# A change to a kernel

A Trainium2 kernel in raw Bass. Each change is traced through the code before it is run; then its result is given, and at the end why.

## The inputs

The reference program's inputs, by name, type and shape:

~~~text
x: float32 [4, 1024, 256]
ctx_768: float32 [4, 77, 192]
mask_BxS2_bk0: bool [4, 77]
L0_xattn_ln_x_g: float32 [192]
L0_xattn_ln_x_b: float32 [192]
L0_xattn_ln_l_g: float32 [256]
L0_xattn_ln_l_b: float32 [256]
L0_xattn_qn_g: float32 [64]
L0_xattn_kn_g: float32 [64]
L0_xattn_Wq: float32 [256, 256]
L0_xattn_Wkv: float32 [512, 192]
L0_xattn_Wlkv: float32 [512, 256]
L0_xattn_Wo: float32 [256, 256]
L0_xattn_bo: float32 [256]
L0_ffn_gate_w: float32 [64, 256]
L0_ffn_gate_bias: float32 [64]
L0_ffn_w_gate: float32 [64, 256, 128]
L0_ffn_w_up: float32 [64, 256, 128]
L0_ffn_w_down: float32 [64, 128, 256]
~~~

## The kernel

This version passes the check below. Parts that the changes do not touch are left out, as marked.

~~~python
from contextlib import ExitStack
import numpy as np
import concourse.bass as bass
from concourse import mybir
F32 = mybir.dt.float32
F32R = mybir.dt.float32r
BF16 = mybir.dt.bfloat16
U32 = mybir.dt.uint32
I32 = mybir.dt.int32
U8 = mybir.dt.uint8
ALU = mybir.AluOpType
ACT = mybir.ActivationFunctionType
AX = mybir.AxisListType
P = 128
B, S, D = 4, 1024, 256
NCTX, DCTX = 77, 192
H, DH = 4, 64
PR = H // 2
TPB = S // P
QT = 4
QW = QT * P
NKT = TPB + 1
NCP = NCTX + 1
NK = S + NCP
VW = DH + 1
VP = 3 * DH
NSC = 3
E, TOPK, G, TG, CAP = 64, 8, 8, 4, 256
EG = E // G
I = 128
ROUTE_SCALE = 2.5
NTOK = B * S
DUMP = CAP
ROW = D + 1 + E
LN_EPS = 1e-5
RMS_EPS = 1e-8
BIG = 1e30
MAGIC = 0x5F3759DF
SIDE = 3
RING = 8
JOIN_PARTS = 8
W_FREE = (16, 22, 39)
W_BUFS = W_FREE[-1]
NPR = 3
KEY_PAIRS = (NKT + 1) // 2
NORMED = {(B - 1, 1): ((0, 2), (2, 4))}
CHOSEN = {}
def key_order(b):
    return (0, 1, 2, 3, 4, 5, 6, 7, TPB) if b == 0 else (4, 5, 6, 7, 0, 1, 2, 3, TPB)
COST = {"z": {"act": 0.6}, "ln_turn": {"pe": 0.25, "act": 0.95}, "qk": {"pe": 1.75, "act": 1.2},
# ... lines 51 to 61 left out
SCORES, VALUES, COPIES = {"pe": 0.95, "act": 1.2}, {"pe": 1.75}, {"act": 2.4}
SLOT = 2.4
STATS_PIECES = 9
CHOICE = ("gates", "group_sums", "groups", "mask_groups", "bar_groups", "best", "replace", "chosen",
          "count", "pos", "slots", "slot_ids", "weights", "scale_weights")
CHOICE_TIME = {"gates": 0.9, "group_sums": 2.2, "groups": 0.85, "mask_groups": 1.4, "bar_groups": 0.45,
               "best": 0.75, "replace": 1.2, "chosen": 0.45, "count": 0.9, "pos": 0.9, "slots": 1.4, "slot_ids": 0.4,
               "weights": 1.2, "scale_weights": 0.65}
ENGINES = ("pe", "act", "dve", "pool", "sp")
UNITS = {"ln_turn": (1, "act"), "qk": (1, "act"), "v": (1, "act"), "q_turn": (1, "act"), "k_turn": (1, "act"),
         "max": (2, "dve"), "max_ctx": (1, "dve"), "qb": (2, "act"), "proj": (1, "dve"), "hn_turn": (1, "act"),
         "logits": (1, "act"), "pos": (1, "dve")}
PATIENCE = 0.3
FILLS = 4
HALF_SCATTERS = 16 * QT * TOPK
PHASE = 2 * NKT * PR
KEY_PACE = 4
ROOM = 1
START = -60
class Plan:
    def __init__(self):
        self.tasks, self.steps, self.blocks = [], [], []
        self.slots, self.load, self.at, self.newest, self.last_scatter = {}, {}, {}, {}, 0
        order = [(b, x, pr) for b in range(B) for x in range(2) for pr in range(PR)]
        n_slots = PHASE * 2 * B
        for g in range(n_slots):
# ... lines 88 to 91 left out
        self.maxima((0, 0, 0), START, -3)
        for n, blk in enumerate(order[1:]):
            self.scales(order[n], 2 * NKT * (n + 1))
        self.put(("residual", 0, 0), 0)
        for b in range(B):
# ... lines 97 to 106 left out
        for g in range(START, 0):
            for t in self.slots.get(g, ()):
                self.add(*t)
        self.add("scores", *order[0], 0)
        for g in range(n_slots):
            n, kt = g // 2, g // 2 % NKT
            if g % 2 == 0 and n + 1 < NKT * len(order):
                self.add("scores", *order[(n + 1) // NKT], (n + 1) % NKT)
            if g % 2:
# ... lines 116 to 124 left out
        rows_made = [self.row_tasks(B - 1, 1, *tiles) for tiles in NORMED[(B - 1, 1)]]
# ... lines 126 to 131 left out
    def fill(self, g, cost):
        for e, c in cost.items():
            at = g
            while c > 0:
                have = self.load.get((e, at), 0.0)
                part = min(c, max(SLOT - have, 0.0))
                self.load[(e, at)] = have + part
                c -= part
                at += 1
    def put(self, t, first, after=(), room=ROOM):
        first = max([first, self.newest.get(t[0], first)] + [self.at[k] + hop for k, hop in after])
        cost = COST[t[0]]
        def over(g):
            return max([0.0] + [self.load.get((e, g), 0.0) + c - SLOT for e, c in cost.items()])
        g = min(range(first, first + room + 1), key=over)
        self.slots.setdefault(g, []).append(t)
        for e, c in cost.items():
            self.load[(e, g)] = self.load.get((e, g), 0.0) + c
        self.at[t] = self.newest[t[0]] = g
        return g
    def chain(self, tasks, first, after=(), pace=0):
        for n, t in enumerate(tasks):
            self.put(t, first + int(pace * n), after)
            after = [(t, 0 if n + 1 < len(tasks) and set(COST[tasks[n + 1][0]]) == set(COST[t[0]]) else 1)]
        return after
    def scales(self, blk, first):
        self.chain([("scale", *blk, q) for q in range(2)], first + 1, pace=2)
    def stats(self, b, first):
        self.put(("x_next", b), first, [(("z", b - 1, TPB), 1)])
        self.chain([("stats", b, n) for n in range(STATS_PIECES)], first, [(("x_next", b), 4)])
    def keys(self, b, first, free, pace):
        begin = max(first, self.at[("stats", b, STATS_PIECES - 1)] + 1 if b else first)
        for pair in range(KEY_PAIRS):
# ... lines 165 to 193 left out
        after = [(("neg", *self.last_blk), 1)] if first > 0 else []
# ... lines 195 to 215 left out
    def add(self, kind, *args):
        if kind == "scores":
            self.steps.append(args)
            if args[3] == 0:
                self.blocks.append(args[:3])
        self.tasks.append((kind, *args))
    def row_tasks(self, b, x, q0, q1):
        out = [("proj", b, x, t) for t in range(q0, q1)]
        out += [("hn_scale", b, x, n, q0, q1) for n in range(4)]
        out += [("hn", b, x, t) for t in range(q0, q1)]
        for t in range(q0, q1):
            out.append(("hn_turn", b, x, t))
            if t > q0:
                out.append(("logits", b, x, t - 1))
        return out + [("logits", b, x, q1 - 1)]
    def route_tasks(self, b, x):
        out = [t for tiles in NORMED.get((b, x), ((0, QT),)) for t in self.row_tasks(b, x, *tiles)]
        last = out.index(("hn", b, x, QT - 1))
        out[last + 1:last + 1] = [("store", b, x), ("residual", b, 1) if x == 0 else ("residual", b + 1, 0)]
        for part in CHOSEN.get((b, x), ((0, QT),)):
            out += [(kind, b, x, *part) for kind in CHOICE]
        return out
    def normed_with(self, b, x, q):
        return next(k for k in NORMED.get((b, x), ((0, QT),)) if k[0] <= q < k[1])
    def needs(self, t):
        kind = t[0]
        def made(b, j, each=NKT, of=1):
            return each * b + key_order(b).index(j) // of
        def tile_at(at):
            return at // NKT, key_order(at // NKT)[at % NKT]
        if kind in ("z", "ln_turn", "qk", "v", "q_turn", "k_turn"):
# ... lines 247 to 316 left out
        elif kind in ("max", "max_ctx"):
# ... lines 318 to 365 left out
        elif kind in CHOICE:
# ... lines 367 to 409 left out
        elif kind == "o_copy":
            n = self.block_no[t[1:]]
            done = [("values", *t[1:], NKT - 1, "pe")]
            if n:
                done += [("scale", *self.blocks[n - 1], q, "dve") for q in range(2)]
                if t[3] == 0:
                    done.append(("proj", *self.blocks[n - 1][:2], QT - 1, "pe"))
            yield "act", 2.4, done
            if t[2:] == (1, 1) or t[1:] == (B - 1, 0, PR - 1):
                yield "sp", 0.3, [("values", *t[1:], NKT - 1, "pe")]
        elif kind == "scale":
            yield "dve", 2.35, [("o_copy", *t[1:4], "act")]
    def normed(self, at):
        b, pair = at // KEY_PAIRS, at % KEY_PAIRS
        return ("norm_q" if pair < KEY_PAIRS - 1 else "norm", b, pair, "pool")
    def schedule(self):
        tasks = self.tasks
        self.block_no = {k: n for n, k in enumerate(self.blocks)}
        self.step_no = {k: n for n, k in enumerate(self.steps)}
        turns = [t for t in tasks if t[0] == "hn_turn"]
        self.rank = {t: n for n, t in enumerate(turns)}
        self.logits = [t for t in tasks if t[0] == "logits"]
        chosen = [t[1:] for t in tasks if t[0] == CHOICE[0]]
# ... lines 433 to 435 left out
        for n, t in enumerate(tasks):
            parts = list(self.needs(t))
            for e, time, done in parts:
                if e == "pe" and t[0] in UNITS:
                    done = done + [(*k, -time) for other, _, need in parts if other == UNITS[t[0]][1] for k in need
                                   if k != (*t, "pe") and type(k[-1]) is str]
                queues[e].setdefault(t[0], []).append((n, t, time, done))
        for e in ENGINES:
            for k in queues[e].values():
                k.reverse()
        end, free = {("stats", 0, STATS_PIECES - 1, "dve"): 16.5}, dict.fromkeys(ENGINES, 0.0)
        self.order = {e: [] for e in ENGINES}
        banks = [None] * SIDE
        filled = 0
        self.units = []
        def ready(e, n, t, time, done):
            at = free[e]
            for k in done:
                late = 0.06
                if type(k[-1]) is float:
                    k, late = k[:-1], k[-1]
                if k not in end:
                    return None
                at = max(at, end[k] + late)
            if e == "pe" and t[0] in UNITS:
                for i in range(UNITS[t[0]][0]):
                    last = banks[(filled + i) % SIDE]
                    if last:
                        if last not in end:
                            return None
                        at = max(at, end[last] + 0.06)
            return at
        best = {}
        while any(queues[e] for e in ENGINES):
            for e in ENGINES:
                if e in best:
                    continue
                can = [(ready(e, *k[-1]), k[-1]) for k in queues[e].values()]
                can = [k for k in can if k[0] is not None]
                if can:
                    soon = min(k[0] for k in can)
                    best[e] = min((k for k in can if k[0] <= soon + PATIENCE), key=lambda k: k[1][0])
            e = min(best, key=lambda k: best[k][0])
            at, (n, t, time, done) = best[e]
            queues[e][t[0]].pop()
            if not queues[e][t[0]]:
                del queues[e][t[0]]
            free[e] = end[(*t, e)] = at + time
            self.order[e].append(t)
            if e == "pe" and t[0] in UNITS:
                count, by = UNITS[t[0]]
                for i in range(count):
                    banks[filled % SIDE] = (*t, by)
                    filled += 1
                self.units += [t] if count == 1 else [(*t, i) for i in range(count)]
            best = {}
        self.end = end
def build(nc, a, out):
    with ExitStack() as ctx:
        def sem(name):
            return ctx.enter_context(nc.semaphore(name))
        slot_rows = nc.dram_tensor("slot_rows", [E * CAP, ROW], F32).ap()
        odd_sum = nc.dram_tensor("odd_sum", [NTOK + DUMP, D], F32).ap()
        names = ["x_loaded", "ctx_loaded", "wqkv_in", "wkvx_in", "qk_g_in", "misc_in", "mask_loaded", "mask_made",
                 "const_made", "empty_made", "pads_made", "filled", "vec_step", "pool_step", "stats_done", "z_made", "unit_full",
                 "emptied_act", "emptied_vec", "squares_summed", "rs_made", "normed", "hi_made", "lo_made", "ql_made",
                 "kb_copied0", "kb_copied1", "neg_made", "scores_full", "probs_made", "values_done",
                 "o_copied", "o_scaled", "xres_loaded", "xres_based", "x2_stored", "hn_scaled", "hn_made", "sel_made",
                 "slots_made", "rows_made", "scattered0", "scattered1",
                 *[f"w_early{n}" for n in range(3)], *[f"w_loaded{n}" for n in range(W_BUFS)],
                 *[f"x_in{n}" for n in range(RING)], "rows_turned", "turned_copied", "gate_up", "silu_made", "h_made",
                 "y_full", "y_made", "added0", "added1", "joined"]
        program(nc, a, out, slot_rows, odd_sum, {n: sem(n) for n in names}, ctx)
def rsqrt(v, link, x, shifted, y, t, pieces=range(4)):
    if 0 in pieces:
        link(v.tensor_scalar(shifted, x.bitcast(U32), 1, None, ALU.logical_shift_right))
        link(v.tensor_scalar(y.bitcast(I32), shifted, -1.0, float(MAGIC), ALU.mult, ALU.add))
    for n in pieces:
        if n > 0:
            link(v.scalar_tensor_tensor(t, y, -0.5, y, ALU.mult, ALU.mult))
            link(v.tensor_tensor(t, t, x, ALU.mult))
            link(v.scalar_tensor_tensor(y, t, 1.5, y, ALU.add, ALU.mult))
def layernorm_stats(v, link, s, m, b, piece):
    eps_v, scale, scale2, half, shifted = (m[n] for n in ("st_v", "ln_s", "st_r", "st_t", "st_i"))
    mean, var = m["mv"][:, :, 0], m["mv"][:, :, 1]
    lat = slice(0, TPB)
    if piece < 3:
        if piece == 0:
            v.wait_ge(s["x_loaded"], 16 * (b + 1))
            v.wait_ge(s["ctx_loaded"], 16 * (b + 1))
        for j in range(3 * piece, 3 * piece + 3):
            src = m["xin"][:, j, :] if j < TPB else m["xctx"][:]
            rj = P if j < TPB else NCTX
            i = v.bn_stats(m["bn"][0:rj, j, :], src)
        link(i)
    elif piece == 3:
        for j in range(NKT):
            rj = P if j < TPB else NCTX
            i = v.bn_aggr(m["mv"][0:rj, j, :], m["bn"][0:rj, j, :])
        link(i)
    elif piece == 4:
        link(v.tensor_scalar(eps_v[:], var, LN_EPS, None, ALU.add))
        rsqrt(v, link, eps_v[:], shifted[:], scale[:], half[:], (0, 1))
    elif piece == 5:
        rsqrt(v, link, eps_v[:], shifted[:], scale[:], half[:], (2, 3))
    elif piece == 6:
        link(v.tensor_tensor(eps_v[:, lat], scale[:, lat], scale[:, lat], ALU.mult))
        link(v.tensor_tensor(eps_v[:, lat], eps_v[:, lat], var[:, lat], ALU.mult))
        link(v.tensor_scalar(eps_v[:, lat], eps_v[:, lat], LN_EPS, None, ALU.add))
        rsqrt(v, link, eps_v[:, lat], shifted[:, lat], scale2[:, lat], half[:, lat], (0,))
    elif piece == 7:
        rsqrt(v, link, eps_v[:, lat], shifted[:, lat], scale2[:, lat], half[:, lat], (1, 2))
    else:
        rsqrt(v, link, eps_v[:, lat], shifted[:, lat], scale2[:, lat], half[:, lat], (3,))
        link(v.tensor_tensor(scale[:, lat], scale[:, lat], scale2[:, lat], ALU.mult))
        v.scalar_tensor_tensor(m["ln_nb"][:], mean, -1.0, scale[:], ALU.mult, ALU.mult).then_inc(s["stats_done"], 1)
def program(nc, a, out, slot_rows, odd_sum, s, ctx):
    def sb(name, shape, dt=F32):
        return ctx.enter_context(nc.sbuf_tensor(name, shape, dt))
    with ExitStack() as first:
        def sb_first(name, shape, dt=F32):
            return first.enter_context(nc.sbuf_tensor(name, shape, dt))
        pool_mem = sb_first("pool", [P, PR * NKT * VP + TPB * D + 4 * 2 * D])
        K = [sb_first("K0", [P, H, NK], F32R), sb_first("K1", [P, H, NK], F32R)]
        Q0, Q1 = sb_first("Q0", [P, H, QW], F32R), [sb_first("Q1a", [P, H, QW], F32R), sb_first("Q1b", [P, H, QW], F32R)]
        QL0 = sb_first("QL0", [P, H, QT, VW], F32R)
# ... lines 562 to 571 left out
        wkvx = sb_first("wkvx_s", [DCTX // 2, 2, 2 * D])
        rows = [sb_first("rows0", [P, QT, ROW]), sb_first("rows1", [P, QT, ROW])]
        reused = (pool_mem, *K, Q0, *Q1, QL0, *QL1, V1, probs, oT, xres, sq, st, Kb, *qbT, wqkv, wkvx, *rows)
        sizes = [int(np.prod(k.shape[1:])) for k in reused]
    (pool_2, K0_2, K1_2, Q0_2, Q1a_2, Q1b_2, QL0_2, QL1a_2, QL1b_2, V1_2, probs_2, oT_2, xres_2, sq_2, st_2,
     Kb_2, qbT0_2, qbT1_2, wqkv_2, wkvx_2, rows0_2, rows1_2) = (
# ... lines 578 to 585 left out
    gam = sb("gam", [P, H, DH])
    ident = sb("ident", [P, P])
    tri = sb("tri", [P, P], BF16)
    ones = sb("ones_b", [P, P], BF16)
# ... lines 590 to 593 left out
    V = [pool_mem[:, 0:x_at].rearrange("p (g t d) -> p g t d", g=PR, t=NKT), V1[:]]
# ... lines 595 to 619 left out
    hi4, lo4 = (rep[:, :, k:k + 32].rearrange("p q (g e) -> p q g e", g=G) for k in (0, 32))
    hi2, lo2, mid2 = (key[:, :, k:k + 16].rearrange("p q (g e) -> p q g e", g=G) for k in (0, 16, 32))
    hi1, lo1, mid1 = (sel[:, :, k:k + 8].rearrange("p q (g e) -> p q g e", g=G) for k in (0, 8, 16))
    gs, pen = (sb(n, [P, QT, G]) for n in ("gs", "pen"))
    gm8, v8, k8, adj = (sb(n, [P, QT, 8]) for n in ("gm8", "v8", "k8", "adj"))
    g4, gr = sb("g4", [P, QT, 8]), sb("gr", [P, QT, 8])
    selb = sb("selb", [P, QT, E], BF16)
    carry = sb("carry", [P, QT + 1, E], BF16)
    wden = sb("wden", [P, QT])
    slot_idx = [sb("slot_idx0", [P, QT, 8], U32), sb("slot_idx1", [P, QT, 8], U32)]
    ps_s = ctx.enter_context(nc.psum_tensor("ps_s", [P, NSC, QW], F32))
    ps_o = ctx.enter_context(nc.psum_tensor("ps_o", [P, 2, QW], F32))
    ps_u = ctx.enter_context(nc.psum_tensor("ps_u", [P, SIDE, 512], F32))
    m = locals()
    def parts(t, count, size):
        return [t[:, size * n:size * (n + 1)] for n in range(count)]
    w_at = parts(pool_2, 8, 3 * D) + parts(K0_2, 5, 3 * D) + parts(Q1a_2, 2, 3 * D) + parts(QL1a_2, 1, 3 * D)
    w_at += parts(Q0_2, 2, 3 * D) + parts(QL0_2, 1, 3 * D) + parts(sq_2, 1, 3 * D) + parts(st_2, 2, 3 * D)
    w_at += parts(K1_2, 5, 3 * D) + parts(Kb_2, 5, 3 * D) + parts(probs_2, 4, 3 * D) + parts(Q1b_2, 2, 3 * D)
# ... lines 639 to 644 left out
    silu, hid = parts(xres_2, 4, CAP)[0:2], parts(xres_2, 4, CAP)[2:4]
    row_ids = sb("row_ids", [P, RING, 2], U32)
    ps_x, ps_g, ps_y = (k.rearrange("p b (t q) -> p b t q", t=2) for k in (ps_s[:, 0:2], ps_u[:, 0:2], ps_o[:, 0:2]))
    slots_dram = slot_rows.rearrange("(e p t) r -> e p t r", p=P, t=2)
    plan = Plan()
    units, steps, blocks = plan.units, plan.steps, plan.blocks
    unit_no = {u: i for i, u in enumerate(units)}
    step_no = {u: i for i, u in enumerate(steps)}
    block_no = {u: i for i, u in enumerate(blocks)}
    logit_units = [u for u in units if u[0] == "logits"]
    turn_units = [u for u in units if u[0] == "hn_turn"]
    pos_units = [u for u in units if u[0] == "pos"]
    scaled_no = {(t[4], *t[1:3]): n for n, t in enumerate(t for t in plan.tasks if t[0] == "hn_scale" and t[3] == 3)}
    part_no = {(*u[1:3], q): n for n, u in enumerate(pos_units) for q in range(u[3], u[4])}
    def owner(u):
        return "vec" if UNITS[u[0]][1] == "dve" else "act"
    emptied = [0] * len(units)
    for e in ("act", "dve"):
        n = 0
        for t in plan.order[e]:
            if t[0] in UNITS and UNITS[t[0]][1] == e:
                for u in [t] if UNITS[t[0]][0] == 1 else [(*t, i) for i in range(2)]:
                    n += 1
                    emptied[unit_no[u]] = n
    def bank(u):
        return ps_u[:, unit_no[u] % SIDE, :]
    def wait_full(eng, u):
        eng.wait_ge(s["unit_full"], unit_no[u] + 1)
    def wait_empty(eng, u):
        eng.wait_ge(s["emptied_" + owner(u)], emptied[unit_no[u]])
    def wait_block(eng, blk):
        eng.wait_ge(s["values_done"], NKT * (block_no[blk] + 1))
    def rows_of(j):
        return P if j < TPB else NCTX
    def queries(b, x):
        return (Q0, QL0) if x == 0 else (Q1[b % 2], QL1[b % 2])
    quarters = st[:].rearrange("p c a (g e) d -> p (c a g) (e d)", e=2).rearrange("p k (f d) -> p k f d", f=4)
    def raw_pairs(at):
        return raw[:, at % 2].rearrange("p c a (g e) d -> p (c a g) e d", e=2)
    def made(b, j, each=NKT, of=1):
        return each * b + key_order(b).index(j) // of
    def of_tiles(pair):
        return slice(0, 4 * PR) if pair < KEY_PAIRS - 1 else slice(2 * PR, 3 * PR)
    def ql_count(at):
        return (KEY_PAIRS - 1) * (at // KEY_PAIRS) + min(at % KEY_PAIRS + 1, KEY_PAIRS - 1)
    def keys_of(pair):
        return slice(2 * PR, of_tiles(pair).stop)
    def norms(r, at, pair):
        flat = r[:, at % 2].rearrange("p c a h -> p (c a h)")
        return flat if pair < KEY_PAIRS - 1 else flat[:, 2 * H:3 * H]
# ... lines 695 to 697 left out
    with ExitStack() as inner, nc.Block() as block:
        inner.enter_context(nc.allow_non_contiguous_dma(reason="small constants"))
        @block.sync
        def _(sp):
            def fill_slots(half):
                mine = slice(half * E // 2, (half + 1) * E // 2)
                sp.dma_start(slot_rows.rearrange("(e p t) r -> p e (t r)", p=P, t=2)[:, mine, :],
                             empty.rearrange("p t r -> p (t r)").unsqueeze(1).to_broadcast([P, E // 2, 2 * ROW])
                             ).then_inc(s["filled"], 16)
            def copy_kb(b, pr):
                for h in range(2 * pr, 2 * pr + 2):
                    high = slice(0, DH) if h % 2 == 0 else slice(DH, 2 * DH)
                    sp.dma_start(Kb[0:DH, h, 0:NK].bitcast(F32), K[b % 2][high, h, :].bitcast(F32)
                                 ).then_inc(s[f"kb_copied{pr}"], 16)
            sp.dma_start(xin, x_dram[0]).then_inc(s["x_loaded"], 16)
            sp.dma_start(xctx[:], a["ctx"][0]).then_inc(s["ctx_loaded"], 16)
            for dst, src in ((ln_g, a["ln_g"]), (ln_b, a["ln_b"]), (wqkv, a["wqkv"])):
                sp.dma_start(dst[:], src).then_inc(s["wqkv_in"], 16)
            sp.dma_start(qk_g[:], a["qk_g"].to_broadcast([P, 2 * DH])).then_inc(s["qk_g_in"], 16)
            for dst, src in ((lx_g, a["lx_g"]), (lx_b, a["lx_b"]), (wkvx, a["wkvx"])):
                sp.dma_start(dst[:], src).then_inc(s["wkvx_in"], 16)
            sp.dma_start(mask_u8[:], a["mask_col"].rearrange("b n o -> n (b o)")).then_inc(s["mask_loaded"], 16)
            sp.dma_start(mask_row8[:], a["mask_row"].rearrange("b o n -> o b n")).then_inc(s["mask_loaded"], 16)
            sp.dma_start(bo[:], a["bo"].to_broadcast([P, D])).then_inc(s["misc_in"], 16)
            sp.dma_start(gate_bias[:], a["gate_bias"].to_broadcast([P, E])).then_inc(s["misc_in"], 16)
            sp.dma_start(wo[:], a["wo"]).then_inc(s["misc_in"], 16)
            sp.dma_start(gate[:], a["gate"]).then_inc(s["misc_in"], 16)
            sp.wait_ge(s["empty_made"], 1)
            fill_slots(0)
            for t in plan.order["sp"]:
                kind = t[0]
                if kind == "kv_done":
                    b = t[1]
                    wait_empty(sp, ("k_turn", b, NKT - 1))
                    if b:
                        wait_block(sp, (b - 1, 1, 0))
                    copy_kb(b, 0)
                    if b == 0:
                        copy_kb(0, 1)
                        fill_slots(1)
                        sp.dma_start(out[NTOK:NTOK + DUMP, :].rearrange("(p t) d -> p t d", t=2),
                                     rows[1][:, 0:2, 0:D]).then_inc(s["filled"], 16)
                        sp.dma_start(odd_sum.rearrange("(p t) d -> p t d", p=P),
                                     rows[1][:, 0:1, 0:D].to_broadcast([P, (NTOK + DUMP) // P, D])
                                     ).then_inc(s["filled"], 16)
                elif kind == "o_copy" and t[2:] == (1, 1):
                    b = t[1]
                    if b + 1 < B:
                        wait_block(sp, t[1:])
                        copy_kb(b + 1, 1)
                    if b == B - 2:
                        sp.wait_ge(s["z_made"], NKT * B)
                        sp.wait_ge(s["lo_made"], KEY_PAIRS * B)
                        sp.wait_ge(s["ql_made"], (KEY_PAIRS - 1) * B)
                        for e in range(W_FREE[0]):
                            sp.dma_start(w_at[e], a["wexp"][e]).then_inc(s["w_early0"], 16)
                elif kind == "o_copy" and t[1:] == (B - 1, 0, PR - 1):
                    wait_block(sp, t[1:])
                    sp.wait_ge(s["squares_summed"], NKT * B)
# ... lines 757 to 769 left out
                elif kind == "x_next":
                    b = t[1]
                    sp.wait_ge(s["z_made"], NKT * b)
                    sp.dma_start(xin, x_dram[b]).then_inc(s["x_loaded"], 16)
                    sp.dma_start(xctx[:], a["ctx"][b]).then_inc(s["ctx_loaded"], 16)
            wait_block(sp, (B - 1, 1, PR - 1))
            for e in range(W_FREE[1], W_FREE[2]):
                sp.dma_start(w_at[e], a["wexp"][e]).then_inc(s["w_early2"], 16)
            def load_rows(e):
                sp.dma_start(xr[e % RING], slots_dram[e]).then_inc(s[f"x_in{e % RING}"], 16)
            for x in range(2):
                sp.wait_ge(s[f"scattered{x}"], B * HALF_SCATTERS)
            sp.wait_ge(s["x2_stored"], 16 * 2 * B)
            for e in range(RING):
                load_rows(e)
            for e in range(RING, E):
                sp.wait_ge(s["y_made"], e - RING + 1)
                load_rows(e)
                later = e - RING + W_BUFS
# ... lines 789 to 791 left out
        def _(pool):
            n_pool = 0
            def link(ins):
                nonlocal n_pool
                n_pool += 1
                ins.then_inc(s["pool_step"], 1)
                pool.wait_ge(s["pool_step"], n_pool)
            link(pool.memset(ident[:], 0.0))
            pool.affine_select(out=ident[:], in_=ident[:], compare_op=ALU.not_equal, fill=1.0, base=0,
                               pattern=[[-1, P]], channel_multiplier=1).then_inc(s["const_made"], 1)
            pool.memset(rows[1][:], 0.0)
            link(pool.memset(empty, 0.0))
            pool.iota(empty[:, :, D:D + 1], pattern=[[P, 2], [0, 1]], base=NTOK, channel_multiplier=1,
                      allow_small_or_imprecise_dtypes=True).then_inc(s["empty_made"], 1)
            pool.wait_ge(s["empty_made"], 1)
# ... lines 807 to 818 left out
            def scatter(b, x, q, k):
                n = part_no[(b, x, q)]
                if k == 0:
                    pool.wait_ge(s["slots_made"], n + 1)
                    pool.wait_ge(s["rows_made"], n + 1)
                    pool.wait_ge(s["hn_made"], QT * (2 * b + x) + q + 1)
                    pool.wait_ge(s["filled"], 16 * FILLS)
                pool.indirect_dma_start(
                    out=slot_rows, out_offset=bass.IndirectOffsetOnAxis(ap=slot_idx[x][:, q, k:k + 1], axis=0),
                    in_=rows[x][:, q, :], in_offset=None, bounds_check=E * CAP - 1,
                    oob_is_err=False).then_inc(s[f"scattered{x}"], 16)
            for t in plan.order["pool"]:
                kind = t[0]
                if kind == "norm":
                    b, pair = t[1:]
                    at = KEY_PAIRS * b + pair
                    rows_ = raw[:, at % 2].rearrange("p c a h d -> p (c a h) d")
                    if pair == KEY_PAIRS - 1:
                        rows_ = rows_[:, 2 * H:3 * H, :]
                    y = norms(rs_y, at, pair)
                    pool.wait_ge(s["rs_made"], at + 1)
                    i = pool.tensor_tensor(rows_, rows_, y.unsqueeze(2).to_broadcast([P, y.shape[1], DH]), ALU.mult)
                    if pair == KEY_PAIRS - 1:
                        i.then_inc(s["normed"], 1)
                    else:
                        link(i)
                elif kind == "norm_q":
# ... lines 846 to 848 left out
                    if at == 0:
                        pool.wait_ge(s["pads_made"], 2)
                    pool.tensor_tensor(mine, mine, gam[:].rearrange("p h d -> p (h d)").unsqueeze(1).to_broadcast(
                        [P, 2, H * DH]), ALU.mult).then_inc(s["normed"], 1)
                elif kind == "lo":
# ... lines 854 to 877 left out
                        pool.wait_ge(s["misc_in"], 16 * 4)
                    pool.wait_ge(s["xres_loaded"], 16 * (2 * b + x + 1))
                    for j in range(QT):
                        pool.tensor_tensor(xres[:, j, :], xres[:, j, :], bo[:], ALU.add
                                           ).then_inc(s["xres_based"], 1)
                elif kind == "scat":
                    scatter(*t[1:])
            for e in range(E):
                pool.wait_ge(s["y_made"], e + 1)
                if e >= 2:
                    pool.wait_ge(s[f"added{e % 2}"], 32 * (e // 2))
                for t in range(2):
                    pool.indirect_dma_start(
                        out=(out, odd_sum)[e % 2],
                        out_offset=bass.IndirectOffsetOnAxis(ap=row_ids[:, e % RING, t:t + 1], axis=0),
                        in_=y_out[e % RING][:, t, :], in_offset=None, bounds_check=NTOK + DUMP - 1, oob_is_err=True,
                        compute_op=ALU.add).then_inc(s[f"added{e % 2}"], 16)
            for parity in range(2):
                pool.wait_ge(s[f"added{parity}"], 16 * E)
            out_v = out[0:NTOK, :].rearrange("(n p t) d -> n p (t d)", p=P, t=NTOK // P // JOIN_PARTS)
            odd_v = odd_sum[0:NTOK, :].rearrange("(n p t) d -> n p (t d)", p=P, t=NTOK // P // JOIN_PARTS)
            for n in range(JOIN_PARTS):
                pool.dma_start(out_v[n], odd_v[n], accum_op=ALU.add, max_dma_last_dim=4096).then_inc(s["joined"], 16)
            pool.wait_ge(s["joined"], 16 * JOIN_PARTS)
        @block.tensor
        def _(pe):
            def free_bank(u):
                if unit_no[u] >= SIDE:
                    wait_empty(pe, units[unit_no[u] - SIDE])
            pe.wait_ge(s["const_made"], 1)
            for t in plan.order["pe"]:
                kind = t[0]
                if t in unit_no:
                    free_bank(t)
                if kind == "ln_turn":
                    b, j = t[1:]
                    w, rj = (P, rows_of(j)) if j < TPB else (DCTX // 2, NCTX)
                    at = made(b, j)
                    pe.wait_ge(s["z_made"], at + 1)
                    for c in range(2):
                        i = pe.transpose(bank(t)[0:w, c * P:c * P + rj], z[0:rj, at % 2, c * w:(c + 1) * w],
                                         ident[0:rj, 0:rj])
                    i.then_inc(s["unit_full"], 1)
                elif kind in ("qk", "v"):
                    b, j = t[1:]
                    rj = rows_of(j)
                    at = made(b, j)
                    wait_empty(pe, ("ln_turn", b, j))
                    w = P if j < TPB else DCTX // 2
                    if b == 0 and kind == "qk" and j in (key_order(b)[0], TPB):
                        pe.wait_ge(s["wqkv_in" if j < TPB else "wkvx_in"], 16 * 3)
                    if kind == "qk":
# ... lines 930 to 939 left out
                elif kind in ("q_turn", "k_turn"):
# ... lines 941 to 947 left out
                    for h in range(H):
                        i = pe.transpose(bank(t)[:, h * P:h * P + rj], st[0:rj, c, key_order(b).index(j) % 2, h, :].bitcast(F32),
                                         ident[0:rj, 0:rj])
                    i.then_inc(s["unit_full"], 1)
                elif kind == "max":
# ... lines 953 to 1031 left out
                elif kind == "hn_turn":
                    b, x, tile = t[1:]
                    pe.wait_ge(s["hn_made"], QT * (2 * b + x) + tile + 1)
                    for c in range(2):
                        i = pe.transpose(bank(t)[:, c * P:(c + 1) * P], rows[x][:, tile, c * P:(c + 1) * P], ident[:])
                    i.then_inc(s["unit_full"], 1)
                elif kind == "logits":
# ... lines 1039 to 1048 left out
                    pe.wait_ge(s["sel_made"], n + 1)
                    first, end = t[3:]
                    for tile in range(first, end):
                        dst = bank(t)[:, tile * E:(tile + 1) * E]
                        pe.matmul(dst, tri[:], selb[:, tile, :], start=(tile == first), stop=False,
                                  skip_group_check=True)
                        i = pe.matmul(dst, ones[:], carry[:, tile, :], start=False, stop=(tile == end - 1),
                                      skip_group_check=True)
                    i.then_inc(s["unit_full"], 1)
            def turn(e):
                pe.wait_ge(s[f"x_in{e % RING}"], 16 * (e // RING + 1))
                if e >= 2:
                    pe.wait_ge(s["turned_copied"], e - 1)
                for k in range(2):
                    for t in range(2):
                        i = pe.transpose(ps_x[:, e % 2, k, t * P:(t + 1) * P], xr[e % RING][:, t, k * P:(k + 1) * P],
                                         ident[:])
                i.then_inc(s["rows_turned"], 1)
            def gate_up(e):
# ... lines 1068 to 1081 left out
            def down(e):
                pe.wait_ge(s["h_made"], e + 1)
                if e >= 2:
                    pe.wait_ge(s["y_made"], e - 1)
                for t in range(2):
                    i = pe.matmul(ps_y[:, e % 2, t, :], hid[e % 2][:, t * P:(t + 1) * P],
                                  w_at[e % W_BUFS][:, 4 * I:4 * I + D], start=True, stop=True)
                i.then_inc(s["y_full"], 1)
            turn(0)
            turn(1)
# ... lines 1092 to 1099 left out
        def _(act):
            for t in plan.order["act"]:
# ... lines 1102 to 1104 left out
                if kind == "z":
# ... lines 1106 to 1110 left out
                    if at >= 2:
                        wait_full(act, [u for u in units if u[0] == "ln_turn"][at - 2])
                    src = xin[:, j, :] if j < TPB else xctx[:]
                    act.activation(z[0:rj, at % 2, 0:w], src, ACT.Identity, scale=ln_s[0:rj, j:j + 1],
# ... lines 1115 to 1218 left out
                elif kind == "hn":
# ... lines 1220 to 1222 left out
                    if tile == 0:
                        if b == 0:
                            act.wait_ge(s["filled"], 16 * FILLS)
                        else:
                            act.wait_ge(s[f"scattered{x}"], HALF_SCATTERS * b)
                    act.activation(rows[x][:, tile, 0:D], xres[:, tile, :], ACT.Identity,
                                   scale=c_y[:, tile:tile + 1], bias=c_nb[:, tile:tile + 1]).then_inc(s["hn_made"], 1)
                elif kind == "hn_turn":
# ... lines 1231 to 1235 left out
                elif kind == "logits":
                    b, x, tile = t[1:]
                    if tile == 0 and 2 * b + x:
                        act.wait_ge(s["sel_made"], part_no[(b, 0, QT - 1) if x else (b - 1, 1, QT - 1)] + 1)
                    act.activation(th[:, tile, :], bank(t)[:, 0:E], ACT.Tanh, scale=0.5
                                   ).then_inc(s["emptied_act"], 1)
            def copy(e):
                act.wait_ge(s["rows_turned"], e + 1)
                if e >= 2:
                    act.wait_ge(s["gate_up"], e - 1)
                act.activation(xT[e % 2], ps_x[:, e % 2, :, :], ACT.Copy).then_inc(s["turned_copied"], 1)
            def gate_of(e):
                act.wait_ge(s["gate_up"], e + 1)
                if e >= 2:
                    act.wait_ge(s["h_made"], e - 1)
                act.activation(silu[e % 2], ps_g[:, e % 2, 0, :], ACT.Silu).then_inc(s["silu_made"], 1)
            copy(0)
            copy(1)
            gate_of(0)
            for e in range(1, E):
                if e < E - 1:
                    copy(e + 1)
                gate_of(e)
        @block.vector
        def _(v):
            n_vec = 0
            def link(ins):
                nonlocal n_vec
                n_vec += 1
                ins.then_inc(s["vec_step"], 1)
                v.wait_ge(s["vec_step"], n_vec)
            v.memset(one_row[:].bitcast(F32), 1.0)
            v.memset(carry[:], 0.0)
            v.memset(g4[:], 3e38)
            v.memset(mv[:], 1.0)
            link(v.memset(mask_row[:].bitcast(F32), -BIG))
            for piece in range(STATS_PIECES):
                layernorm_stats(v, link, s, m, 0, piece)
            v.wait_ge(s["qk_g_in"], 16)
            for h in range(H):
                i = v.scalar_tensor_tensor(gam[:, h, :], qk_g[:, 0:DH], DH ** -0.5, qk_g[:, DH:2 * DH], ALU.mult,
                                           ALU.mult)
            i.then_inc(s["pads_made"], 1)
            v.wait_ge(s["mask_loaded"], 32)
            v.tensor_scalar(mask_bias[:], mask_u8[:], BIG, -BIG, ALU.mult, ALU.add)
            v.tensor_scalar(mask_row[:, :, 0:NCTX], mask_row8[:], BIG, -BIG, ALU.mult, ALU.add
                            ).then_inc(s["mask_made"], 1)
            n_part = 0
            for t in plan.order["dve"]:
                kind = t[0]
                if kind in ("max_ctx", "proj", "pos"):
# ... lines 1287 to 1425 left out
                elif kind == "slot_ids":
                    if b and tiles.start == 0:
                        v.wait_ge(s[f"scattered{x}"], HALF_SCATTERS * b)
                    link(v.tensor_scalar(adj[:, tiles, :], k8[:, tiles, :], 0.0, 1e6, ALU.is_equal, ALU.mult))
                    v.scalar_tensor_tensor(slot_idx[x][:, tiles, :], k8[:, tiles, :], -1.0, adj[:, tiles, :], ALU.add,
                                           ALU.add).then_inc(s["slots_made"], 1)
                elif kind == "weights":
                    link(v.tensor_tensor(wsel_, sc_, selb[:, tiles, :], ALU.mult))
# ... lines 1434 to 1436 left out
                elif kind == "scale_weights":
                    link(v.scalar_tensor_tensor(rows[x][:, tiles, D + 1:ROW], wsel_, ROUTE_SCALE,
                                                wden_.unsqueeze(2).to_broadcast([P, n_tiles, E]), ALU.mult, ALU.mult))
                    ids = slice(QT * x + tiles.start, QT * x + tiles.stop)
                    v.tensor_copy(rows[x][:, tiles, D:D + 1], token_id[:, ids].unsqueeze(2)).then_inc(s["rows_made"], 1)
                    if x == 1 and tiles.stop == QT:
                        v.wait_ge(s["rows_made"], n_part)
                        link(v.tensor_scalar(token_id[:], token_id[:], float(S), None, ALU.add))
            def hidden(e):
                v.wait_ge(s["silu_made"], e + 1)
                if e >= 2:
                    v.wait_ge(s["y_full"], e - 1)
                v.tensor_tensor(hid[e % 2], silu[e % 2], ps_g[:, e % 2, 1, :], ALU.mult).then_inc(s["h_made"], 1)
            def weigh(e):
                r = e % RING
                v.wait_ge(s["y_full"], e + 1)
                if e >= RING:
                    v.wait_ge(s[f"added{e % 2}"], 32 * ((e - RING) // 2 + 1))
                for t in range(2):
                    v.tensor_scalar(y_out[r][:, t, :], ps_y[:, e % 2, t, :], xr[r][:, t, D + 1 + e:D + 2 + e], None, ALU.mult)
                v.tensor_copy(row_ids[:, r, :].unsqueeze(2), xr[r][:, :, D:D + 1]).then_inc(s["y_made"], 1)
            hidden(0)
            for e in range(1, E):
                hidden(e)
                weigh(e - 1)
            weigh(E - 1)
def kernel(x, ctx_768, mask_BxS2_bk0, L0_xattn_ln_x_g, L0_xattn_ln_x_b, L0_xattn_ln_l_g, L0_xattn_ln_l_b,
# ... lines 1464 to 1466 left out
    from concourse.bass_utils import run_bass_kernel_spmd
    def chunks(wt, rows):
        return wt.reshape(-1, rows, wt.shape[-1]).transpose(1, 0, 2)
    arr = np.asarray
    mask = arr(mask_BxS2_bk0)
    wg = arr(L0_ffn_w_gate).reshape(E, 2, P, I).transpose(0, 2, 1, 3).reshape(E, P, 2 * I)
    wu = arr(L0_ffn_w_up).reshape(E, 2, P, I).transpose(0, 2, 1, 3).reshape(E, P, 2 * I)
    data = {
        "x": arr(x).reshape(NTOK, D),
        "ctx": arr(ctx_768),
        "mask_col": mask.reshape(B, NCTX, 1),
        "mask_row": mask.reshape(B, 1, NCTX),
# ... lines 1479 to 1493 left out
    for name, value in data.items():
        arrays[f"in_{name}"] = np.ascontiguousarray(value)
        aps[name] = nc.dram_tensor(f"in_{name}", value.shape, mybir.dt.from_np(value.dtype),
                                   kind="ExternalInput").ap()
    out = nc.dram_tensor("out_rows", (NTOK + DUMP, D), F32, kind="ExternalOutput").ap()
# ... lines 1499 to 1502 left out
~~~

## The check

Each version is built for the chip and then run in the instruction-level simulator with its race detector on. The run must end, and the outputs must be finite and agree with the reference within bounds. A version can fail by a data race, a semaphore race, a deadlock, NaN or inf, wrong values, a read of memory that it has not written, or a refusal by the build. The simulator fills memory that was never written with NaN and refuses most reads of bytes that still belong to an earlier tile. The race detector takes semaphore waits and drains, with what follows from them, as order. Queue order serves between TensorE's matmuls and transposes, except in the row-tile case below; on another engine it does not order a compute instruction's write after an earlier compute instruction's read, whatever the distance. It also counts as data races, when nothing orders them, two engines on one PSUM bank and 32-partition quadrant, reads included; two matmuls from different row tiles of one tiling mode into one bank and quadrant; and two Pool instructions in which different Q7 cores both read or both write the same 16 partitions, the cores being counted from each operand's start partition. A wait on an engine's compute instruction covers its earlier compute instructions. Most reads of SBUF or PSUM bytes last written under another tensor's name are refused, padding included.

## Change 1, to the kernel above

~~~diff
--- before.py
+++ after.py
@@ -38,6 +38,7 @@
 MAGIC = 0x5F3759DF
 SIDE = 3
 RING = 8
+PLANES = 3
 JOIN_PARTS = 8
 W_FREE = (16, 22, 39)
 W_BUFS = W_FREE[-1]
@@ -72,7 +73,9 @@
          "max": (2, "dve"), "max_ctx": (1, "dve"), "qb": (2, "act"), "proj": (1, "dve"), "hn_turn": (1, "act"),
          "logits": (1, "act"), "pos": (1, "dve")}
 PATIENCE = 0.3
-FILLS = 4
+IDLE, FILLED, TURN = 0.7, 0.8, 0.11
+FILLS = 5
+LAST, IDLE_LAST = 4, 80
 HALF_SCATTERS = 16 * QT * TOPK
 PHASE = 2 * NKT * PR
 KEY_PACE = 4
@@ -446,7 +449,7 @@
         end, free = {("stats", 0, STATS_PIECES - 1, "dve"): 16.5}, dict.fromkeys(ENGINES, 0.0)
         self.order = {e: [] for e in ENGINES}
         banks = [None] * SIDE
-        filled = 0
+        filled = scored = valued = 0
         self.units = []
         def ready(e, n, t, time, done):
             at = free[e]
@@ -480,6 +483,10 @@
             queues[e][t[0]].pop()
             if not queues[e][t[0]]:
                 del queues[e][t[0]]
+            if e == "pe" and at - free[e] > IDLE and (not scored or valued == len(self.steps)):
+                self.order[e].append(("idle", int(FILLED * (at - max(free[e], 2.0)) / TURN)))
+            scored += t[0] == "scores" and e == "pe"
+            valued += t[0] == "values" and e == "pe"
             free[e] = end[(*t, e)] = at + time
             self.order[e].append(t)
             if e == "pe" and t[0] in UNITS:
@@ -495,7 +502,7 @@
         def sem(name):
             return ctx.enter_context(nc.semaphore(name))
         slot_rows = nc.dram_tensor("slot_rows", [E * CAP, ROW], F32).ap()
-        odd_sum = nc.dram_tensor("odd_sum", [NTOK + DUMP, D], F32).ap()
+        sums = [nc.dram_tensor(f"sum{n}", [NTOK + DUMP, D], F32).ap() for n in range(1, PLANES)]
         names = ["x_loaded", "ctx_loaded", "wqkv_in", "wkvx_in", "qk_g_in", "misc_in", "mask_loaded", "mask_made",
                  "const_made", "empty_made", "pads_made", "filled", "vec_step", "pool_step", "stats_done", "z_made", "unit_full",
                  "emptied_act", "emptied_vec", "squares_summed", "rs_made", "normed", "hi_made", "lo_made", "ql_made",
@@ -504,8 +511,8 @@
                  "slots_made", "rows_made", "scattered0", "scattered1",
                  *[f"w_early{n}" for n in range(3)], *[f"w_loaded{n}" for n in range(W_BUFS)],
                  *[f"x_in{n}" for n in range(RING)], "rows_turned", "turned_copied", "gate_up", "silu_made", "h_made",
-                 "y_full", "y_made", "added0", "added1", "joined"]
-        program(nc, a, out, slot_rows, odd_sum, {n: sem(n) for n in names}, ctx)
+                 "y_full", "y_made", *[f"added{n}" for n in range(PLANES)], *[f"joined{n}" for n in range(JOIN_PARTS)]]
+        program(nc, a, out, slot_rows, sums, {n: sem(n) for n in names}, ctx)
 def rsqrt(v, link, x, shifted, y, t, pieces=range(4)):
     if 0 in pieces:
         link(v.tensor_scalar(shifted, x.bitcast(U32), 1, None, ALU.logical_shift_right))
@@ -549,7 +556,7 @@
         rsqrt(v, link, eps_v[:, lat], shifted[:, lat], scale2[:, lat], half[:, lat], (3,))
         link(v.tensor_tensor(scale[:, lat], scale[:, lat], scale2[:, lat], ALU.mult))
         v.scalar_tensor_tensor(m["ln_nb"][:], mean, -1.0, scale[:], ALU.mult, ALU.mult).then_inc(s["stats_done"], 1)
-def program(nc, a, out, slot_rows, odd_sum, s, ctx):
+def program(nc, a, out, slot_rows, sums, s, ctx):
     def sb(name, shape, dt=F32):
         return ctx.enter_context(nc.sbuf_tensor(name, shape, dt))
     with ExitStack() as first:
@@ -737,9 +744,10 @@
                         fill_slots(1)
                         sp.dma_start(out[NTOK:NTOK + DUMP, :].rearrange("(p t) d -> p t d", t=2),
                                      rows[1][:, 0:2, 0:D]).then_inc(s["filled"], 16)
-                        sp.dma_start(odd_sum.rearrange("(p t) d -> p t d", p=P),
-                                     rows[1][:, 0:1, 0:D].to_broadcast([P, (NTOK + DUMP) // P, D])
-                                     ).then_inc(s["filled"], 16)
+                        for plane in sums:
+                            sp.dma_start(plane.rearrange("(p t) d -> p t d", p=P),
+                                         rows[1][:, 0:1, 0:D].to_broadcast([P, (NTOK + DUMP) // P, D])
+                                         ).then_inc(s["filled"], 16)
                 elif kind == "o_copy" and t[2:] == (1, 1):
                     b = t[1]
                     if b + 1 < B:
@@ -884,32 +892,42 @@
                     scatter(*t[1:])
             for e in range(E):
                 pool.wait_ge(s["y_made"], e + 1)
-                if e >= 2:
-                    pool.wait_ge(s[f"added{e % 2}"], 32 * (e // 2))
+                if e >= PLANES:
+                    pool.wait_ge(s[f"added{e % PLANES}"], 32 * (e // PLANES))
                 for t in range(2):
                     pool.indirect_dma_start(
-                        out=(out, odd_sum)[e % 2],
+                        out=(out, *sums)[e % PLANES],
                         out_offset=bass.IndirectOffsetOnAxis(ap=row_ids[:, e % RING, t:t + 1], axis=0),
                         in_=y_out[e % RING][:, t, :], in_offset=None, bounds_check=NTOK + DUMP - 1, oob_is_err=True,
-                        compute_op=ALU.add).then_inc(s[f"added{e % 2}"], 16)
-            for parity in range(2):
-                pool.wait_ge(s[f"added{parity}"], 16 * E)
-            out_v = out[0:NTOK, :].rearrange("(n p t) d -> n p (t d)", p=P, t=NTOK // P // JOIN_PARTS)
-            odd_v = odd_sum[0:NTOK, :].rearrange("(n p t) d -> n p (t d)", p=P, t=NTOK // P // JOIN_PARTS)
+                        compute_op=ALU.add).then_inc(s[f"added{e % PLANES}"], 16)
+            for n in range(PLANES):
+                pool.wait_ge(s[f"added{n}"], 32 * len(range(n, E, PLANES)))
+            out_v, *sum_v = (k[0:NTOK, :].rearrange("(n p t) d -> n p (t d)", p=P, t=NTOK // P // JOIN_PARTS)
+                             for k in (out, *sums))
+            for plane in range(1, PLANES):
+                for n in range(JOIN_PARTS):
+                    if plane > 1:
+                        pool.wait_ge(s[f"joined{n}"], 16 * (plane - 1))
+                    pool.dma_start(out_v[n], sum_v[plane - 1][n], accum_op=ALU.add, max_dma_last_dim=4096
+                                   ).then_inc(s[f"joined{n}"], 16)
             for n in range(JOIN_PARTS):
-                pool.dma_start(out_v[n], odd_v[n], accum_op=ALU.add, max_dma_last_dim=4096).then_inc(s["joined"], 16)
-            pool.wait_ge(s["joined"], 16 * JOIN_PARTS)
+                pool.wait_ge(s[f"joined{n}"], 16 * (PLANES - 1))
         @block.tensor
         def _(pe):
             def free_bank(u):
                 if unit_no[u] >= SIDE:
                     wait_empty(pe, units[unit_no[u] - SIDE])
+            def idle(turns):
+                for n in range(turns):
+                    pe.transpose(ps_s[:, 2, 0:P], ident[:], ident[:])
             pe.wait_ge(s["const_made"], 1)
             for t in plan.order["pe"]:
                 kind = t[0]
                 if t in unit_no:
                     free_bank(t)
-                if kind == "ln_turn":
+                if kind == "idle":
+                    idle(t[1])
+                elif kind == "ln_turn":
                     b, j = t[1:]
                     w, rj = (P, rows_of(j)) if j < TPB else (DCTX // 2, NCTX)
                     at = made(b, j)
@@ -1055,6 +1073,8 @@
                         i = pe.matmul(dst, ones[:], carry[:, tile, :], start=False, stop=(tile == end - 1),
                                       skip_group_check=True)
                     i.then_inc(s["unit_full"], 1)
+            pe.wait_ge(s["scattered1"], B * HALF_SCATTERS - 16 * LAST)
+            idle(IDLE_LAST)
             def turn(e):
                 pe.wait_ge(s[f"x_in{e % RING}"], 16 * (e // RING + 1))
                 if e >= 2:
@@ -1451,7 +1471,7 @@
                 r = e % RING
                 v.wait_ge(s["y_full"], e + 1)
                 if e >= RING:
-                    v.wait_ge(s[f"added{e % 2}"], 32 * ((e - RING) // 2 + 1))
+                    v.wait_ge(s[f"added{(e - RING) % PLANES}"], 32 * ((e - RING) // PLANES + 1))
                 for t in range(2):
                     v.tensor_scalar(y_out[r][:, t, :], ps_y[:, e % 2, t, :], xr[r][:, t, D + 1 + e:D + 2 + e], None, ALU.mult)
                 v.tensor_copy(row_ids[:, r, :].unsqueeze(2), xr[r][:, :, D:D + 1]).then_inc(s["y_made"], 1)
~~~

### Trace

1. Hunks in order.
 - Constants: `PLANES = 3`; `FILLS` 4 to 5; `IDLE, FILLED, TURN`; `LAST, IDLE_LAST = 4, 80`.
 - `schedule`: counters `scored`, `valued`; `("idle", n)` entries go into `order["pe"]` only.
 - `build`: `sums` holds two DRAM planes, sum1 and sum2; semaphores `added0..2` and `joined0..7`.
 - sync: both planes are zeroed from `rows[1]`, each adding 16 to `filled`.
 - gpsimd: expert scatter-adds rotate over three planes, then joins run plane by plane.
 - tensor: `idle()` transposes `ident` into `ps_s[:, 2, 0:P]`; a wait on `scattered1` and 80 idle turns stand before the expert phase.
 - vector: `weigh` waits on `added{(e - RING) % PLANES}`.

2. Does `FILLS = 5` match the increments? `fill_slots(0)`, `fill_slots(1)`, the `out` tail and two planes make 5 x 16 = 80. `pool.wait_ge(s["filled"], 16 * FILLS)` and the ACT wait for `b == 0` both ask for 80, which is all of them. Each plane has 4096 + 256 = 4352 rows, 34 per partition, so the whole plane is written before any accumulate reads it. The source `rows[1]` is not overwritten by `hn` before 80 arrives.

3. Expert adds. e = 0, 1, 2 go to out, sum1, sum2 without a wait. e = 3 waits `added0 >= 32`, which is both DMAs of e = 0. e = 32 (plane 2) waits 32 * 10 = 320; experts 2, 5, ..., 29 are ten. e = 63 (plane 0) waits 32 * 21 = 672; experts 0, 3, ..., 60 are 21. At most one expert is in flight per plane, so each of these counts is met by one set of increments only.

4. Reuse of the `y_out` and `row_ids` ring in `weigh`. e = 8 needs expert 0 done: plane 0, 32 * (0 // 3 + 1) = 32. e = 35 needs expert 27: plane 0, 32 * 10 = 320, and 27 is the tenth expert there. e = 63 needs expert 55: plane 1, 32 * 19 = 608, and 55 is the nineteenth. Expert 58 cannot add to `added1` until 608 has been reached, so the set is exact again.

5. Joins. Final counts are 32 * 22 = 704, 32 * 21 = 672 and 672, matching `len(range(n, E, PLANES))`. Plane 1 issues eight accumulates into disjoint parts of `out`. Plane 2 first waits `joined{n} >= 16`, the full count of the earlier accumulate on the same bytes. The Trainium skill (DMA: Bandwidth & Descriptors) says an accumulate loses another write that lands between its read and write; this wait is what keeps the two apart. The last wait is 32 per part. Shapes agree: 4096 rows = 8 x 128 x 4.

6. Semaphore supply. The list comes to about 111 names with 39 `w_loaded` and 8 `x_in`, below the 256 on the core, of which some are reserved.

7. Idle transposes before the first scores. `pe.wait_ge(s["const_made"], 1)` precedes the loop, so `ident` is complete. The operands are fp32 in SBUF and the output is fp32, 512 bytes inside one 2 KiB bank. A negative or zero turn count gives an empty `range`. The tuple `("idle", n)` is not in `unit_no`, so no `ps_u` bank is taken, and `end` is never asked for it. Could it hit an open group in bank 2? The condition `not scored` holds only while no scores task is in the PE order, so none exists yet. Later scores follow on the same TensorE queue, and matmuls there complete in program order. Idle uses the full 128-row array.

8. Idle transposes after the attention. `valued == len(self.steps)` is true only when every values task stands earlier in the PE order. Values consume the probabilities that ACT made from `ps_s`, so PE has to have waited for the last such read. The wait itself is in omitted lines; the `probs_made` semaphore exists for it. The expert phase uses `ps_x = ps_s[:, 0:2]`, so bank 2 has no later reader. No PSUM conflict is visible.

9. The added wait `pe.wait_ge(s["scattered1"], B * HALF_SCATTERS - 16 * LAST)`. `HALF_SCATTERS` = 16 * 4 * 8 = 512, so the target is 2048 - 64 = 1984. The semaphore receives 128 DMAs of 16, of which 32 belong to the last half (b = 3, x = 1). Can it deadlock? No: PE has already issued all turns, logits and pos units, and the scatters depend on no later PE instruction.

10. Which increments meet 1984? Before b = 3 the count is exact: `act.wait_ge(s[f"scattered{x}"], HALF_SCATTERS * b)` holds back new `hn` rows until 1536, and scatters of b = 3 wait on `hn_made`. From 1536 to 2048, 32 indirect DMAs are issued by `scatter`, with waits only at `k == 0` and only on `slots_made`, `rows_made`, `hn_made` and `filled`. None of these waits on an earlier scatter. So the last four DMAs may be in flight beside the 28 before them.

11. Does the Pool queue order their completions? The Trainium skill (DMA: Bandwidth & Descriptors) says nothing orders DMAs across the 16 engines, and that a shared semaphore can reach a count through a later DMA's early increments while an earlier one is unfinished. Hence 1984 can be reached by 28 whole DMAs, or by 27 plus partial increments of the rest. Different increments meet the wait, and the last 64 are not ordered with it.

12. Is there a line that makes the set unique? In the other printed waits on DMA semaphores the target equals everything issued so far: `HALF_SCATTERS * b`, `B * HALF_SCATTERS` in sync, 32 per expert per plane, `16 * FILLS`, one semaphore per `x_in` slot. Here the target lies 64 below the issued total and nothing stops the last four. The wait protects no data, since `turn(e)` waits on `x_in`, which sync loads only after the full 2048 on both halves. Data is therefore safe, yet a semaphore race is judged on the wait itself.

13. Weighing. The planes, the joins and the fills count out exactly, and bank 2 shows no conflict. The fault met first, and the only one found, is the partial-count wait at 1984 on `scattered1`. The remaining doubt is whether the detector treats indirect DMAs of one Pool queue as completing in order; if so, the kernel should end with right values. The forecast is a semaphore race reported at the PE wait.

Verdict before the run: it fails with a semaphore race (chance of passing: 29 in 100).

### Result

The version failed with a semaphore race.

~~~text
SemaphoreRace: PE (I-6388) waits for semaphore $142 scattered1 >= 1984, which can be met by Pool (I-1365) (incremented it to 1552), Pool (I-1368) (incremented it to 1568), Pool (I-1371) (incremented it to 1584), Pool (I-1374) (incremented it to 1600), Pool (I-1377) (incremented it to 1616), Pool (I-1380) (incremented it to 1632), Pool (I-1383) (incremented it to 1648), Pool (I-1386) (incremented it to 1664), Pool (I-1393) (incremented it to 1680), Pool (I-1396) (incremented it to 1696), Pool (I-1399) (incremented it to 1712), Pool (I-1402) (incremented it to 1728), Pool (I-1405) (incremented it to 1744), Pool (I-1408) (incremented it to 1760), Pool (I-1411) (incremented it to 1776), Pool (I-1414) (incremented it to 1792), Pool (I-1421) (incremented it to 1808), Pool (I-1424) (incremented it to 1824), Pool (I-1427) (incremented it to 1840), Pool (I-1430) (incremented it to 1856), Pool (I-
~~~

## Trying a fix

Steps 9 to 11 found this fault. PE's wait for `scattered1` >= 1984 leaves 64 of 2048 uncounted; the message, cut after 1856, lists Pool increments from 1552. A repair must give the last `LAST` scatters their own semaphore, so 1984 becomes the total, and make sync wait for both.

~~~diff
--- before.py
+++ after.py
@@ -509,5 +509,5 @@
                  "kb_copied0", "kb_copied1", "neg_made", "scores_full", "probs_made", "values_done",
                  "o_copied", "o_scaled", "xres_loaded", "xres_based", "x2_stored", "hn_scaled", "hn_made", "sel_made",
-                 "slots_made", "rows_made", "scattered0", "scattered1",
+                 "slots_made", "rows_made", "scattered0", "scattered1", "scattered_last",
                  *[f"w_early{n}" for n in range(3)], *[f"w_loaded{n}" for n in range(W_BUFS)],
                  *[f"x_in{n}" for n in range(RING)], "rows_turned", "turned_copied", "gate_up", "silu_made", "h_made",
@@ -787,5 +787,6 @@
                 sp.dma_start(xr[e % RING], slots_dram[e]).then_inc(s[f"x_in{e % RING}"], 16)
             for x in range(2):
-                sp.wait_ge(s[f"scattered{x}"], B * HALF_SCATTERS)
+                sp.wait_ge(s[f"scattered{x}"], B * HALF_SCATTERS - 16 * LAST * x)
+            sp.wait_ge(s["scattered_last"], 16 * LAST)
             sp.wait_ge(s["x2_stored"], 16 * 2 * B)
             for e in range(RING):
@@ -826,4 +827,6 @@
                       allow_small_or_imprecise_dtypes=True).then_inc(s["const_made"], 1)
             def scatter(b, x, q, k):
+                last = (b, x, q) == (B - 1, 1, QT - 1) and k >= TOPK - LAST
+                landed = s["scattered_last" if last else f"scattered{x}"]
                 n = part_no[(b, x, q)]
                 if k == 0:
@@ -835,5 +838,5 @@
                     out=slot_rows, out_offset=bass.IndirectOffsetOnAxis(ap=slot_idx[x][:, q, k:k + 1], axis=0),
                     in_=rows[x][:, q, :], in_offset=None, bounds_check=E * CAP - 1,
-                    oob_is_err=False).then_inc(s[f"scattered{x}"], 16)
+                    oob_is_err=False).then_inc(landed, 16)
             for t in plan.order["pool"]:
                 kind = t[0]
~~~

`scattered1` now receives exactly 124 increments of 16, which is 1984, so PE's wait needs all of them. The four remaining scatters give 64 on `scattered_last`, and sync waits for all three totals before loading rows. Earlier waits stop at 1536 and keep their sets. One more semaphore stays below the 256 on the core, of which some are reserved. The risk is a left-out wait for 2048 on `scattered1`, which would deadlock, or a second fault hidden in the idle turns or planes. Passing seems likely. Chance of passing: 83 in 100.

The patched version passed the check.

The run passes, which confirms that 28 b = 3 scatters left on `scattered1` make 1984 an exact total; not run on a chip. This cures the race. The try's "must" was too strong: by the code, a PE wait for the full 2048 would also be exact, though the idling would then start only after the last scatters; not run. With the patch, idling can still overlap the last four scatters. The cost is one semaphore, one more sync wait, and a split that holds only while `LAST` is at most `TOPK`. The forecast's fear of a left-out wait for 2048 was a guess, and no deadlock came. No run tested the idle turns, planes or joins alone.

## Why change 1 failed

The rule that decides is the check's: one wait must not be reachable by different sets of unordered increments. The Trainium skill's page on DMA gives the physical ground, that engines finish independently and a shared count can pass early. Before the change the printed waits on `scattered1` asked for all that had been issued.

No data is at stake in the failing version: only `idle(IDLE_LAST)` follows the wait before `turn`. By the code a chip would merely start idling at another moment; not run.

The trace in hindsight. The forecast was right, by the right cause. Steps 10 and 11 decided it, and they hold.

Step 12 is false in "the target equals everything issued so far". In `weigh`, e = 8 waits for 32 on `added0`, while experts 3 and 6 may already have been issued there, 96 in all. Those waits are safe because each expert's adds wait for the plane's previous expert, so the uncounted increments are ordered after the counted ones.

Step 8 rested on left-out waits for `probs_made`. The result settles step 13's doubt: the check does not take indirect DMAs of one Pool queue as completing in order. The patched version keeps the planes, joins, fills and idle turns as the change wrote them, and passes with them.

To carry over. When a wait is added for part of a DMA semaphore's total, check that each increment beyond the target is ordered after the wait, or after the increments that the wait counts. If it is ordered after neither, different increments can meet the wait, even where it guards no data.
